# A change to a kernel

A Trainium2 kernel in raw Bass. Each change is traced through the code before it is run; then its result is given, and at the end why.

## The inputs

From the reference program:

~~~python
kernel_name = 'mk_flamingo_gated_d1_seqx_r4_f7a218'
~~~

The reference program's inputs, by name, type and shape:

~~~text
x: float32 [16, 112, 256]
ctx_1024: float32 [16, 375, 256]
mask_BxS2_bk0: bool [16, 375]
g_xattn: float32 [1]
g_ffn: float32 [1]
L0_xattn_ln_x_w: float32 [256]
L0_xattn_ln_x_b: float32 [256]
L0_xattn_ln_l_w: float32 [256]
L0_xattn_ln_l_b: float32 [256]
L0_xattn_Wq: float32 [256, 512]
L0_xattn_Wkv: float32 [256, 1024]
L0_xattn_q_scale: float32 [64]
L0_xattn_k_scale: float32 [64]
L0_xattn_Wo: float32 [512, 256]
L0_xattn_ln_o_w: float32 [256]
L0_xattn_ln_o_b: float32 [256]
L0_ffn_Wg: float32 [256, 8]
L0_ffn_W1: float32 [8, 256, 1024]
L0_ffn_b1: float32 [8, 1024]
L0_ffn_W2: float32 [8, 1024, 256]
L0_ffn_b2: float32 [8, 256]
~~~

## The kernel

This version passes the check below. Parts that the changes do not touch are left out, as marked.

~~~python
from contextlib import ExitStack
import concourse.bass as bass
from concourse import mybir
ALU = mybir.AluOpType
ACT = mybir.ActivationFunctionType
AX = mybir.AxisListType
F32 = mybir.dt.float32
F32R = mybir.dt.float32r
BF16 = mybir.dt.bfloat16
F16 = mybir.dt.float16
I32 = mybir.dt.int32
U32 = mybir.dt.uint32
# ... lines 13 to 22 left out
    def __init__(self, half, par, batches, steady=False):
        self.half, self.par, self.steady = half, par, steady
# ... lines 25 to 35 left out
):
    B, S, D = x.shape
# ... lines 38 to 41 left out
    E, _, FF = W1.shape
    KD = D // P
    KI = INNER // P
    KF = FF // P
# ... lines 46 to 52 left out
    CAP = TOK * 2 // E
    ST = CAP // S
# ... lines 55 to 57 left out
    assert CP * R == M and ST * S == CAP and B * E == P and KEYS < 512
    tokens = nc.dram_tensor("tokens_scratch", [TOK, D], F32).ap()
    out_rows = out.rearrange("b t d -> (b t) d")
# ... lines 61 to 80 left out
    def wait_for(eng, sem, count):
        if isinstance(count, int) and count <= 0:
            return
        eng.wait_ge(sem, count)
    def run_slots(eng, do):
        for slot in FIRST:
            do(slot)
        with eng.Fori(*LOOP) as half:
# ... lines 89 to 92 left out
    with ExitStack() as stack:
        def sb(name, shape, dt=F32):
            return stack.enter_context(nc.sbuf_tensor(name, shape, dt))
        def ps(name, shape, dt=F32):
            return stack.enter_context(nc.psum_tensor(name, shape, dt))
        def sem(name):
            return stack.enter_context(nc.semaphore(name))
        diff = sb("diff", [P, P], I32)
        same = sb("same", [P, P], I32)
# ... lines 102 to 109 left out
        raw2 = sb("raw2", [P, KF * D])
        wg = sb("wg", [P, KD, E])
# ... lines 112 to 115 left out
        b1_rows = sb("b1_rows", [E * KF, P])
        b1T = sb("b1T", [P, E * KF])
        b2_all = sb("b2_all", [S, E, D])
        logits = sb("logits", [S, B * E])
        x1 = sb("x1", [S, 2, D])
        x2 = sb("x2", [S, 2, D])
        carry = sb("carry", [S, P, 5], BF16)
        ids_i = sb("ids_i", [S, B * E], I32)
        tok_i = sb("tok_i", [S, B * E], I32)
        slots_i = sb("slots_i", [S, CAP], I32)
# ... lines 126 to 181 left out
        tied = sb("tied", [S, B * E])
        score = sb("score", [P, S])
        fold = sb("fold", [P, S], I32)
        key = sb("key", [P, S], I32)
        half_i = sb("half_i", [P, 2, S], I32)
        hi_f = sb("hi_f", [P, S])
        lo_f = sb("lo_f", [P, S])
        hit = sb("hit", [P, TRIES, S])
        cand = sb("cand", [P, TRIES])
        ahead = sb("ahead", [P, TRIES])
        tries = sb("tries", [P, TRIES])
        step = sb("step", [P, TRIES])
        passed = sb("passed", [P, 1])
        reached = sb("reached", [P, TRIES])
        count = sb("count", [P, TRIES], BF16)
        bound = sb("bound", [P, 1])
        need = sb("need", [P, 1])
        earlier = sb("earlier", [P, 1])
        gt_b = sb("gt_b", [P, S], BF16)
        eq_b = sb("eq_b", [P, S], BF16)
        eq_count = sb("eq_count", [P, 1], BF16)
        gt_count = sb("gt_count", [P, 1], BF16)
        first_eq = sb("first_eq", [P, S])
        chosen = sb("chosen", [P, S], BF16)
        chosen_count = sb("chosen_count", [P, 1])
        before_c = sb("before_c", [P, P], BF16)
        eqT = sb("eqT", [S, P], BF16)
        chosenT = sb("chosenT", [S, P], BF16)
        place = sb("place", [S, P])
        sig = sb("sig", [S, P])
        rest = sb("rest", [S, P])
        onehot = sb("onehot", [S, B, CAP], BF16)
        carry_e = sb("carry_e", [S, 2, B, 5], BF16)
        idx_f = sb("idx_f", [S, ST])
        idx = sb("idx", [S, 2, ST], I32)
        gate_s = sb("gate_s", [S, ST])
        gate_v = sb("gate_v", [S, 2, ST])
        ex = sb("ex", [S, 2, ST, D])
        exT = sb("exT", [P, 2, KD, CAP], F32R)
        w1 = sb("w1", [P, 2, 2, KD, FF], F32R)
        w2 = sb("w2", [P, 2, 2, KF, D], F32R)
        hid = sb("hid", [P, 2, CAP])
        hidT = sb("hidT", [P, 2, KF, CAP], F32R)
        y_b = sb("y_b", [S, ST, D])
        y = sb("y", [S, 2, ST, D])
        bankS = ps("bankS", [P, 2, 512])
        bankP = ps("bankP", [P, 512])
        bankT = [ps("bankT0", [P, 512]), ps("bankT1", [P, 512])]
        bankK = ps("bankK", [P, 512])
        bankV = ps("bankV", [P, 512])
        bankO = ps("bankO", [P, 512])
        bankY = (bankK, bankV)
        bankX = (bankP, bankT[0])
        raw_in = [sem("raw_in0"), sem("raw_in1")]
        res_in = [sem("res_in0"), sem("res_in1")]
        small_in = sem("small_in")
        qk_in = sem("qk_in")
        wkv_in, wq_in, wo_in = sem("wkv_in"), sem("wq_in"), sem("wo_in")
        mask_in = sem("mask_in")
        x1_out = [sem("x1_out0"), sem("x1_out1")]
        x2_out = [sem("x2_out0"), sem("x2_out1")]
        w1_in, w2_in = sem("w1_in"), sem("w2_in")
        rows_in = sem("rows_in")
        ex_in = [sem("ex_in0"), sem("ex_in1")]
        y_out = [sem("y_out0"), sem("y_out1")]
        iota_done = sem("iota_done")
        waited = sem("waited")
        def settle(eng):
            eng.sem_inc(waited, 1)
        const_done = sem("const_done")
        pool_set = sem("pool_set")
        tanh_done = sem("tanh_done")
        qk_done = sem("qk_done")
        stat_done, mv_done, rstd_done = sem("stat_done"), sem("mv_done"), sem("rstd_done")
        xn_done, z0_done = sem("xn_done"), sem("z0_done")
        stat2_done, mv2_done, rstd2_done, z0x_done = sem("stat2_done"), sem("mv2_done"), sem("rstd2_done"), sem("z0x_done")
        eps_done, eps2_done = sem("eps_done"), sem("eps2_done")
        zc_mul, zc_done, zl_mul, zl_done = sem("zc_mul"), sem("zc_done"), sem("zl_mul"), sem("zl_done")
        t_full, t_free = [sem("t_full0"), sem("t_full1")], [sem("t_free0"), sem("t_free1")]
        k_full, k_free = sem("k_full"), sem("k_free")
        kn_done = sem("kn_done")
        sq_done, ss_done, max_done, rn_done = sem("sq_done"), sem("ss_done"), sem("max_done"), sem("rn_done")
        v_full, v_free = sem("v_full"), sem("v_free")
        nm_done = sem("nm_done")
        s_full, neg_done, exp_done = sem("s_full"), sem("neg_done"), sem("exp_done")
        p_full, p_free = sem("p_full"), sem("p_free")
        pv_done = sem("pv_done")
        rden_done, on_done = sem("rden_done"), sem("on_done")
        wo_full, wo_stat, wo_mv, wo_eps, wo_rstd, wo_free = (
            sem(n) for n in ("wo_full", "wo_stat", "wo_mv", "wo_eps", "wo_rstd", "wo_free"))
        yw_done, yb_done, x1_done = sem("yw_done"), sem("yb_done"), sem("x1_done")
        g_stat, g_mv, g_eps, g_rstd, x2_done = (sem(n) for n in ("g_stat", "g_mv", "g_eps", "g_rstd", "x2_done"))
        t_high = sem("t_high")
        w_high, w_low = sem("w_high"), sem("w_low")
        v_step = sem("v_step")
        score_full = sem("score_full")
        counted, totalled = sem("counted"), sem("totalled")
        eqT_full, eqT_copied, prefix_full = sem("eqT_full"), sem("eqT_copied"), sem("prefix_full")
# ... lines 280 to 285 stand in the diff
        ext_high = sem("ext_high")
        h_full, h_free, hid_done = sem("h_full"), sem("h_free"), sem("hid_done")
        hid_high = sem("hid_high")
        w1_high, w1_low, w2_high, w2_low = sem("w1_high"), sem("w1_low"), sem("w2_high"), sem("w2_low")
        carry_done = sem("carry_done")
        y_full, y_free, y_done = sem("y_full"), sem("y_free"), sem("y_done")
        v_exp, gate_sum = sem("v_exp"), sem("gate_sum")
        N_SMALL = 7
        block = stack.enter_context(nc.Block())
        wkv_raw = raw1[:, :].rearrange("p (k n) -> p k n", k=KD)
        wq_raw = raw2[:, 0:KD * INNER].rearrange("p (k n) -> p k n", k=KD)
        wo_raw = raw2[:, KD * INNER:KD * INNER + KI * D].rearrange("p (k n) -> p k n", k=KI)
        def pieces(n, width, flat=False):
            if flat:
                return lambda bank: bank[:, 0:n * width]
            return lambda bank: bank[:, 0:n * width].rearrange("p (c k) -> p c k", c=n)
        def products(out, lhs, rhs, first, last):
            for n, (a, b) in enumerate(((0, 0), (0, 1), (1, 0))):
                mm = nc.tensor.matmul(out, lhs(a), rhs(b), start=first and n == 0, stop=last and n == 2)
            return mm
        @block.sync
        def _(sp):
            def load_raw(slot, k):
                b, par, n = slot.at(k)
                wait_for(sp, z0_done, b - 1)
                wait_for(sp, xn_done, b - 1)
                sp.dma_start(ctx_in[:, par, :, :], ctx_1024[b].rearrange("(p r) d -> p r d", r=R)).then_inc(raw_in[par], 16)
                sp.dma_start(x_in[:, par, :], x[b]).then_inc(raw_in[par], 16)
            def load_res(slot, k):
                b, par, n = slot.at(k)
                wait_for(sp, x1_done, b - 1)
# ... lines 317 to 359 left out
            sp.dma_start(raw2[:, :].rearrange("p (k n) -> p k n", k=KF), W2[0].rearrange("(k p) n -> p k n", p=P)).then_inc(w2_in, 16)
            with sp.Fori(LOOP[0], LOOP[1] - 1) as half:
# ... lines 362 to 365 left out
            def load_expert(e):
# ... lines 367 to 369 left out
                sp.dma_start(raw2[:, :].rearrange("p (k n) -> p k n", k=KF), W2[e].rearrange("(k p) n -> p k n", p=P)).then_inc(w2_in, 16)
            with sp.Fori(1, E) as e:
                load_expert(e)
        @block.gpsimd
        def _(pool):
# ... lines 375 to 378 left out
            nc.gpsimd.iota(ids_i[:, :], [[1, B], [0, E]], base=0, channel_multiplier=0)
            nc.gpsimd.iota(tok_i[:, :], [[0, B * E]], base=0, channel_multiplier=1).then_inc(iota_done, 1)
# ... lines 381 to 445 left out
                    nc.gpsimd.tensor_tensor(z[0:S, R, :], z0[0:S, R, :], lat_w[0:S, 0, :], ALU.mult).then_inc(zl_mul, 1)
                    wait_for(pool, zl_mul, b + 1)
                    nc.gpsimd.tensor_tensor(z[0:S, R, :], z[0:S, R, :], lat_w[0:S, 1, :], ALU.add).then_inc(zl_done, 1)
                if slot.tail:
                    b, par, n = slot.at(-1)
                    wait_for(pool, wo_free, b + 1)
                    wait_for(pool, const_done, 2)
                    wait_for(pool, x1_out[par], 16 * (n + 1))
                    nc.gpsimd.tensor_tensor(x1[:, par, :], y_o[:, :], o_w[0:S, 0, :], ALU.mult).then_inc(yw_done, 1)
                    wait_for(pool, yw_done, b + 1)
                    nc.gpsimd.tensor_tensor(x1[:, par, :], x1[:, par, :], o_w[0:S, 1, :], ALU.add).then_inc(yb_done, 1)
                    wait_for(pool, yb_done, b + 1)
                    wait_for(pool, res_in[par], 16 * (n + 1))
                    nc.gpsimd.tensor_tensor(x1[:, par, :], x1[:, par, :], x_res[:, par, :], ALU.add).then_inc(x1_done, 1)
            run_slots(pool, do)
            def gather(e, par, n):
                wait_for(pool, idx_done, e + 1)
                wait_for(pool, ext_full, 2 * (e - 1))
                settle(pool)
                for t in range(ST):
                    nc.gpsimd.indirect_dma_start(
                        ex[:, par, t, :], None, tokens[:, :],
                        bass.IndirectOffsetOnAxis(ap=idx[:, par, t:t + 1], axis=0),
                        bounds_check=TOK - 1).then_inc(ex_in[par], 16)
            def scatter(e, par, n):
                wait_for(pool, y_done, e + 1)
                if par:
                    wait_for(pool, y_out[0], 16 * ST * (n + 1))
                else:
                    wait_for(pool, y_out[1], 16 * ST * n)
                settle(pool)
                for t in range(ST):
                    nc.gpsimd.indirect_dma_start(
                        out_rows[:, :], bass.IndirectOffsetOnAxis(ap=idx[:, par, t:t + 1], axis=0),
                        y[:, par, t, :], None, bounds_check=TOK - 1,
                        compute_op=ALU.add).then_inc(y_out[par], 16)
            def lows(e, par):
                wait_for(pool, w1_high, e + 1)
                nc.gpsimd.tensor_tensor(w1[:, par, 1, :, :].rearrange("p k n -> p (k n)"), raw1[:, :],
                                        w1[:, par, 0, :, :].rearrange("p k n -> p (k n)").bitcast(F32),
                                        ALU.subtract).then_inc(w1_low, 1)
                wait_for(pool, w2_high, e + 1)
                nc.gpsimd.tensor_tensor(w2[:, par, 1, :, :].rearrange("p k n -> p (k n)"), raw2[:, :],
                                        w2[:, par, 0, :, :].rearrange("p k n -> p (k n)").bitcast(F32),
                                        ALU.subtract).then_inc(w2_low, 1)
# ... lines 491 to 496 stand in the diff
            for par in range(2):
# ... lines 498 to 512 stand in the diff
        def _(act):
            act.wait_ge(wkv_in, 16)
            nc.scalar.activation(wkv[:, 0, :, :], wkv_raw, ACT.Copy).then_inc(w_high, 1)
            act.wait_ge(wq_in, 16)
            nc.scalar.activation(wq[:, 0, :, :], wq_raw, ACT.Copy).then_inc(w_high, 1)
            def small_products():
                act.wait_ge(small_in, 16 * N_SMALL)
                nc.scalar.activation(tanhs[:, :], gains[:, :], ACT.Tanh).then_inc(tanh_done, 1)
                act.wait_ge(wo_in, 16)
                nc.scalar.activation(wo[:, 0, :, :], wo_raw, ACT.Copy).then_inc(w_high, 1)
            def empty_t(slot, name, dst, cols):
                bank = t_bank_of(name)
                wait_for(act, t_full[bank], t_number(slot, name))
                nc.scalar.activation(dst, cols(bankT[bank]), ACT.Copy).then_inc(t_free[bank], 1)
            def high_t(slot, name, dst, cols, **kw):
                bank = t_bank_of(name)
                wait_for(act, t_full[bank], t_number(slot, name))
                nc.scalar.activation(dst, cols(bankT[bank]), ACT.Copy, **kw).then_inc(t_high, 1)
            def take_k(slot, m):
                b, _, _ = slot.at(1)
                rows = KR if m < KT else S
                wait_for(act, k_full, 5 * b + m + 1)
                wait_for(act, ss_done, 5 * b + (m - 1 if m else 0))
                nc.scalar.activation(sq[0:rows, m % 2, :], bankK[0:rows, 0:INNER], ACT.Square).then_inc(sq_done, 1)
                wait_for(act, kn_done, 5 * b + (m - 2 if m < 2 else m - 1 if m < KT else 0))
                nc.scalar.activation(kraw[0:rows, m % 2 if m < KT else 2, :], bankK[0:rows, 0:INNER], ACT.Copy).then_inc(k_free, 1)
            def empty_v(slot, t):
                b, par, _ = slot.at(1)
                wait_for(act, v_full, KT * b + t + 1)
                nc.scalar.activation(V[0:KR, par, t, :], bankV[0:KR, 0:INNER], ACT.Copy).then_inc(v_free, 1)
            def empty_k(slot, t):
# ... lines 544 to 553 left out
            def empty_p(n, h):
                wait_for(act, p_full, n)
                wait_for(act, pv_done, n - 2)
                nc.scalar.activation(pT[0:KR, h % 2, :, :],
                                     bankP[0:KR, 0:KT * S].rearrange("p (t s) -> p t s", t=KT),
                                     ACT.Copy).then_inc(p_free, 1)
            def do(slot):
                if not slot.steady and slot.s == 0:
                    small_products()
                for h in range(H):
# ... lines 564 to 587 left out
                    if h == 4 and slot.gate:
                        b, _, _ = slot.at(-2)
                        empty_t(slot, "gate", logits[:, bass.ds(b * E, E)], lambda bank: bank[0:S, 0:E])
# ... lines 591 to 601 left out
                            take_k(slot, 0)
                            empty_v(slot, 0)
                        if h == 2:
                            empty_v(slot, 1)
                        if h == 3:
                            empty_k(slot, 0)
                        if h == 4:
                            empty_k(slot, 1)
                        if h == 6:
                            empty_v(slot, 2)
                        if h == 7:
                            empty_v(slot, 3)
            run_slots(act, do)
            for bank in range(2):
                act.wait_ge(t_free[bank], T_ALL[bank])
            nc.scalar.activation(sig[:, :], logits[:, :], ACT.Sigmoid).then_inc(sig_done, 1)
            def highs(e, par):
                wait_for(act, w1_in, 16 * (e + 1))
                wait_for(act, h_full, KF * (e - 1))
                nc.scalar.activation(w1[:, par, 0, :, :].rearrange("p k n -> p (k n)"), raw1[:, :], ACT.Copy).then_inc(w1_high, 1)
                wait_for(act, w2_in, 16 * (e + 1))
                wait_for(act, y_full, 2 * (e - 1))
                nc.scalar.activation(w2[:, par, 0, :, :].rearrange("p k n -> p (k n)"), raw2[:, :], ACT.Copy).then_inc(w2_high, 1)
            def high_ex(e):
                for kc in range(KD):
                    wait_for(act, ext_full, 2 * e + kc + 1)
                    nc.scalar.activation(exT[:, 0, kc, :], bankX[kc][:, 0:CAP], ACT.Copy).then_inc(ext_high, 1)
            def hidden(e):
                for f in range(KF):
                    wait_for(act, h_full, KF * e + f + 1)
                    wait_for(act, hid_done, KF * e + f - 1)
# ... lines 633 to 638 stand in the diff
            highs(1, 1)
            with act.Fori(0, E // 2 - 1) as n:
                for par in range(2):
                    high_ex(2 * n + 1 + par)
                    hidden(2 * n + 1 + par)
                    highs(2 * n + 2 + par, par)
            high_ex(E - 1)
            hidden(E - 1)
        @block.vector
        def _(dve):
            dve.wait_ge(iota_done, 1)
            nc.vector.tensor_scalar(ident[:, :], diff[:, :], float(P), None, ALU.is_equal)
            nc.vector.tensor_scalar(same[:, :], diff[:, :], E - 1, None, ALU.bitwise_and).then_inc(v_step, 1)
            nc.vector.memset(nm[:, :, M:KEYS], 0.0)
            nc.vector.memset(nm[:, :, KEYS:KP], MASKED)
            nc.vector.memset(xT[:, :, :, KEYS:KP].bitcast(F32), 0.0)
            nc.vector.memset(ones_b[:, :], 1.0)
            nc.vector.tensor_scalar(upto[:, :], diff[:, :], float(P), None, ALU.is_ge)
            nc.vector.tensor_scalar(before_e[:, :], diff[:, :], float(P), None, ALU.is_gt).then_inc(const_done, 1)
            n_steps = [1]
            def link(ins):
                n_steps[0] += 1
                ins.then_inc(v_step, 1)
                dve.wait_ge(v_step, n_steps[0])
            dve.wait_ge(v_step, 1)
            link(nc.vector.tensor_scalar(same_e[:, :], same[:, :], 0.0, None, ALU.is_equal))
            link(nc.vector.tensor_tensor(before_e[:, :], before_e[:, :], same_e[:, :], ALU.mult))
            link(nc.vector.tensor_copy(ident_b[:, :], ident[:, :]))
            dve.wait_ge(iota_done, 2)
            nc.vector.tensor_copy(slots16[:, :], slots_i[:, :])
            nc.vector.tensor_copy(carry[:, :, 0], ids_i[:, :])
            link(nc.vector.tensor_copy(carry[:, :, 1], tok_i[:, :]))
# ... lines 671 to 682 left out
            def norm_rows(slot):
# ... lines 684 to 686 left out
                nc.vector.tensor_scalar(xn[:, :], x_in[:, par, :], mean_var[0:S, R, 0:1], rstd[0:S, R:R + 1],
                                        ALU.subtract, ALU.mult).then_inc(xn_done, 1)
                for r in range(R):
                    last = nc.vector.tensor_scalar(z0[0:CP, r, :], ctx_in[:, par, r, :], mean_var[0:CP, r, 0:1],
                                                   rstd[0:CP, r:r + 1], ALU.subtract, ALU.mult)
# ... lines 692 to 700 left out
            def norm_end(slot):
# ... lines 702 to 704 left out
                nc.vector.tensor_scalar(z0[0:S, R, :], xn[:, :], mean_var2[0:S, 0:1], rstd2[0:S, :],
                                        ALU.subtract, ALU.mult).then_inc(z0x_done, 1)
# ... lines 707 to 727 left out
            def mask_row(slot):
                b, par, _ = slot.at(1)
                wait_for(dve, mask_in, 16)
                nc.vector.tensor_scalar(nm[:, par, 0:M].rearrange("s (r p) -> s r p", r=R),
                                        mask8[:, bass.ds(b * M, M)].rearrange("s (p r) -> s r p", r=R),
# ... lines 733 to 760 left out
            def out_norm(slot):
# ... lines 762 to 764 left out
                nc.vector.tensor_scalar(y_o[:, :], bankV[0:S, 0:D], mv_o[:, 0:1], rstd_o[:, :],
                                        ALU.subtract, ALU.mult).then_inc(wo_free, 1)
# ... lines 767 to 773 left out
            def gate_norm(slot):
# ... lines 775 to 777 left out
                nc.vector.tensor_scalar(x2[:, par, :], x1[:, par, :], mv_g[:, 0:1], rstd_g[:, :],
                                        ALU.subtract, ALU.mult).then_inc(x2_done, 1)
            def low_t(slot, name, dst, cols, high, scale=None):
                bank = t_bank_of(name)
                wait_for(dve, t_high, high_number(slot, name))
                if scale is None:
                    nc.vector.tensor_tensor(dst, cols(bankT[bank]), high.bitcast(F32), ALU.subtract).then_inc(t_free[bank], 1)
                else:
                    nc.vector.scalar_tensor_tensor(out=dst, in0=cols(bankT[bank]), scalar=scale, in1=high.bitcast(F32),
                                                   op0=ALU.mult, op1=ALU.subtract).then_inc(t_free[bank], 1)
# ... lines 788 to 805 left out
            for n, (parts, raw) in enumerate(((wkv, wkv_raw), (wq, wq_raw))):
                dve.wait_ge(w_high, n + 1)
                nc.vector.tensor_tensor(parts[:, 1, :, :], raw, parts[:, 0, :, :].bitcast(F32), ALU.subtract).then_inc(w_low, 1)
            def small_products():
# ... lines 810 to 813 left out
                nc.vector.tensor_tensor(wo[:, 1, :, :], wo_raw, wo[:, 0, :, :].bitcast(F32), ALU.subtract).then_inc(w_low, 1)
# ... lines 815 to 880 left out
            link(nc.vector.tensor_copy(score[:, :], bankT[1][:, 0:S]))
            bits = score[:, :].bitcast(I32)
            link(nc.vector.tensor_scalar(fold[:, :], bits, 31, 0x7FFFFFFF, ALU.arith_shift_right, ALU.bitwise_and))
            link(nc.vector.tensor_tensor(key[:, :], bits, fold[:, :], ALU.bitwise_xor))
            nc.vector.tensor_scalar(half_i[:, 0, :], key[:, :], 16, None, ALU.arith_shift_right)
            link(nc.vector.tensor_scalar(half_i[:, 1, :], key[:, :], 0xFFFF, None, ALU.bitwise_and))
            nc.vector.tensor_scalar(hi_f[:, :], half_i[:, 0, :], HI_UNIT, None, ALU.mult)
            link(nc.vector.tensor_copy(lo_f[:, :], half_i[:, 1, :]))
            def search(values, start, unit, base):
# ... lines 890 to 893 left out
                link(nc.vector.memset(step[:, :], top))
                first = n_steps[0]
                with dve.Fori(0, BITS // 4) as i:
# ... lines 897 to 908 left out
                        dve.wait_ge(v_step, first + 4 * i + 2 * m + 1)
                        nc.vector.scalar_tensor_tensor(out=cand[:, :], in0=step[:, :], scalar=passed[:, :], in1=ahead[:, :],
                                                       op0=ALU.mult, op1=ALU.add)
                        nc.vector.tensor_scalar(step[:, :], step[:, :], 0.25, None, ALU.mult).then_inc(v_step, 1)
                        dve.wait_ge(v_step, first + 4 * i + 2 * m + 2)
                n_steps[0] = first + BITS
            search(hi_f[:, :], -2.0 ** (BITS - 1) * HI_UNIT, HI_UNIT, 0)
            link(nc.vector.tensor_scalar(bound[:, :], cand[:, 0:1], -0.25 * HI_UNIT, None, ALU.add))
            link(nc.vector.scalar_tensor_tensor(out=lo_f[:, :], in0=hi_f[:, :], scalar=bound[:, :], in1=lo_f[:, :],
                                                op0=ALU.subtract, op1=ALU.add))
            search(lo_f[:, :], 0.0, 1.0, BITS // 2)
            link(nc.vector.tensor_scalar(bound[:, :], cand[:, 0:1], -0.25, None, ALU.add))
            with nc.allow_low_precision(reason="counts up to 112 are exact"):
                nc.vector.tensor_scalar(eq_b[:, :], lo_f[:, :], bound[:, :], None, ALU.is_equal, ALU.add,
                                        accum_out=eq_count[:, :]).then_inc(eq_done, 1)
                nc.vector.tensor_scalar(gt_b[:, :], lo_f[:, :], bound[:, :], None, ALU.is_gt, ALU.add,
                                        accum_out=gt_count[:, :]).then_inc(eq_done, 1)
            dve.wait_ge(eqT_full, 1)
            nc.vector.tensor_copy(eqT[:, :], bankP[0:S, 0:P // 2].bitcast(BF16)).then_inc(eqT_copied, 1)
            dve.wait_ge(prefix_full, 1)
            link(nc.vector.tensor_copy(earlier[:, :], bankO[:, 1:2]))
            link(nc.vector.tensor_scalar(need[:, :], bankO[:, 0:1], -1.0, float(CAP), ALU.mult, ALU.add))
            link(nc.vector.tensor_scalar(first_eq[:, :], bankS[:, 0, 0:S], earlier[:, :], need[:, :], ALU.add, ALU.is_le))
            link(nc.vector.tensor_tensor(first_eq[:, :], first_eq[:, :], eq_b[:, :], ALU.mult))
            link(nc.vector.tensor_tensor(first_eq[:, :], first_eq[:, :], gt_b[:, :], ALU.add))
            link(nc.vector.tensor_scalar(chosen[:, :], first_eq[:, :], 1.0, None, ALU.mult, ALU.add,
                                         accum_out=chosen_count[:, :]))
            nc.vector.tensor_scalar(before_c[:, :], before_e[:, :], chosen_count[:, :], None, ALU.mult).then_inc(chosen_done, 1)
            dve.wait_ge(chosen_full, 1)
            link(nc.vector.tensor_copy(chosenT[:, :], bankP[0:S, 0:P // 2].bitcast(BF16)))
# ... lines 939 to 952 stand in the diff
                    "s (b e) c -> s b (e c)", e=E)[:, :, bass.ds(e * 5, 5)]).then_inc(carry_done, 1)
                for b in range(B):
                    last = nc.vector.tensor_scalar(onehot[:, b, :], slots16[:, :], place[:, bass.ds(b * E + e, 1)],
                                                   None, ALU.is_equal)
                    if b % HOT == HOT - 1:
                        last.then_inc(hot_done, 1)
            def lows_ex(e):
                for kc in range(KD):
                    wait_for(dve, ext_high, 2 * e + kc + 1)
                    nc.vector.tensor_tensor(exT[:, 1, kc, :], bankX[kc][:, 0:CAP], exT[:, 0, kc, :].bitcast(F32),
                                            ALU.subtract).then_inc(ext_free, 1)
            def split_hidden(e):
                for f in range(KF):
                    wait_for(dve, h_free, KF * e + f + 1)
                    wait_for(dve, y_full, 2 * e)
                    nc.vector.tensor_copy(hidT[:, 0, f, :], hid[:, f % 2, :]).then_inc(hid_high, 1)
                    wait_for(dve, hid_high, KF * e + f + 1)
                    nc.vector.tensor_tensor(hidT[:, 1, f, :], hid[:, f % 2, :], hidT[:, 0, f, :].bitcast(F32),
                                            ALU.subtract).then_inc(hid_done, 1)
            def ids(e, par, n):
                wait_for(dve, id_full, e + 1)
                wait_for(dve, y_out[par], 16 * ST * n)
                got = bankO[0:S, 0:8 * ST].rearrange("s (t c) -> s t c", c=8)
                nc.vector.tensor_copy(idx_f[:, :], got[:, :, 1])
                nc.vector.tensor_copy(gate_s[:, :], got[:, :, 2]).then_inc(v_exp, 1)
                wait_for(dve, v_exp, 2 * e + 1)
                nc.vector.scalar_tensor_tensor(out=idx[:, par, :], in0=got[:, :, 0], scalar=float(S), in1=idx_f[:, :],
                                               op0=ALU.mult, op1=ALU.add).then_inc(idx_done, 1)
                nc.vector.tensor_tensor(gate_s[:, :], got[:, :, 3], gate_s[:, :], ALU.add).then_inc(v_exp, 1)
                wait_for(dve, v_exp, 2 * e + 2)
                nc.vector.tensor_tensor(gate_v[:, par, :], got[:, :, 4], gate_s[:, :], ALU.add).then_inc(gate_sum, 1)
                wait_for(dve, gate_sum, 2 * e + 1)
                nc.vector.tensor_scalar(gate_v[:, par, :], gate_v[:, par, :], tanhs[0:S, 1:2], None, ALU.mult).then_inc(gate_sum, 1)
            def results(e, par, n):
                wait_for(dve, y_done, e)
                for half in range(2):
                    wait_for(dve, y_full, 2 * e + half + 1)
                    nc.vector.tensor_tensor(y_b[:, 2 * half:2 * half + 2, :],
                                            bankY[half][0:S, 0:2 * D].rearrange("s (t d) -> s t d", t=2),
                                            b2_all[:, bass.ds(e, 1), :].to_broadcast([S, 2, D]), ALU.add).then_inc(y_free, 1)
                wait_for(dve, y_free, 2 * e + 2)
                wait_for(dve, gate_sum, 2 * e + 2)
# ... lines 995 to 1026 stand in the diff
            def t_bank(slot, name):
                bank = t_bank_of(name)
                wait_for(pe, t_free[bank], t_number(slot, name) - 1)
                return bankT[bank], t_full[bank]
            def t_taken(slot, name):
                wait_for(pe, t_free[t_bank_of(name)], t_number(slot, name))
            def transpose_x(slot, kc):
                b, _, _ = slot.at(1)
                wait_for(pe, zc_done, b + 1)
                wait_for(pe, zl_done, b + 1)
                bank, full = t_bank(slot, f"xT{kc}")
                for r in range(R):
                    nc.tensor.transpose(bank[:, r * CP:(r + 1) * CP], z[0:CP, r, kc * P:(kc + 1) * P], ident[0:CP, 0:CP])
                nc.tensor.transpose(bank[:, M:KEYS], z[0:S, R, kc * P:(kc + 1) * P], ident[0:S, 0:S]).then_inc(full, 1)
            def keys(slot, t):
                b, _, _ = slot.at(1)
                for kc in range(KD):
                    t_taken(slot, f"xT{kc}")
                wait_for(pe, w_low, 1)
                wait_for(pe, k_free, 5 * b + t)
                for kc in range(KD):
                    last = products(bankK[0:KR, 0:INNER], lambda a: xT[:, a, kc, t * KR:(t + 1) * KR],
                                    lambda a: wkv[:, a, kc, 0:INNER], kc == 0, kc == KD - 1)
                last.then_inc(k_full, 1)
            def queries(slot):
                b, _, _ = slot.at(1)
                wait_for(pe, w_low, 2)
                wait_for(pe, k_free, 5 * b + KT)
                for kc in range(KD):
                    last = products(bankK[0:S, 0:INNER], lambda a: xT[:, a, kc, M:KEYS], lambda a: wq[:, a, kc, :],
                                    kc == 0, kc == KD - 1)
# ... lines 1058 to 1135 left out
            def gate_logits(slot):
# ... lines 1137 to 1139 left out
                for kc in range(KD):
                    last = nc.tensor.matmul(bank[0:S, 0:E], x2T[:, kc, :], wg[:, kc, :], start=(kc == 0), stop=(kc == KD - 1))
# ... lines 1142 to 1199 left out
            nc.tensor.transpose(bankT[1][:, 0:S], tied[:, :], ident[0:S, 0:S]).then_inc(score_full, 1)
            with pe.Fori(0, BITS) as i:
# ... lines 1202 to 1215 left out
            nc.tensor.transpose(bankT[1][:, 0:E * KF], b1_rows[:, :], ident[0:E * KF, 0:E * KF]).then_inc(b1_full, 1)
            def find(e, par):
                wait_for(pe, carry_done, e + 1)
                wait_for(pe, gate_sum, 2 * e)
                for b in range(B):
                    if b % HOT == 0:
                        wait_for(pe, hot_done, e * (B // HOT) + b // HOT + 1)
                    for t in range(ST):
                        last = nc.tensor.matmul(bankO[0:S, 8 * t:8 * t + 5], onehot[:, b, t * S:(t + 1) * S],
                                                carry_e[:, par, b, :], start=(b == 0 and t == 0), stop=(b == B - 1),
                                                skip_group_check=True)
                last.then_inc(id_full, 1)
            def transpose_ex(e, par, n):
                wait_for(pe, ex_in[par], 16 * ST * (n + 1))
                wait_for(pe, ext_free, 2 * e)
                for kc in range(KD):
                    for t in range(ST):
                        last = nc.tensor.transpose(bankX[kc][:, t * S:(t + 1) * S], ex[:, par, t, kc * P:(kc + 1) * P],
                                                   ident[0:S, 0:S])
                    last.then_inc(ext_full, 1)
            def expert_in(e, par, n):
                wait_for(pe, w1_low, e + 1)
                wait_for(pe, ext_free, 2 * (e + 1))
                for f in range(KF):
                    wait_for(pe, h_free, KF * e + f - 1)
                    for kc in range(KD):
                        last = products(bankS[:, f % 2, 0:CAP], lambda a: w1[:, par, a, kc, f * P:(f + 1) * P],
                                        lambda a: exT[:, a, kc, :], kc == 0, kc == KD - 1)
                    last.then_inc(h_full, 1)
            def expert_out(e, par, n):
                wait_for(pe, w2_low, e + 1)
                wait_for(pe, hid_done, KF * (e + 1))
                for half in range(2):
                    wait_for(pe, y_free, 2 * (e - 1) + half + 1)
                    for t in range(2):
                        rows = (2 * half + t) * S
                        for f in range(KF):
                            last = products(bankY[half][0:S, t * D:(t + 1) * D], lambda a: hidT[:, a, f, rows:rows + S],
# ... lines 1254 to 1274 stand in the diff
        'L0_ffn_b1', 'L0_ffn_W2', 'L0_ffn_b2']
_OUTS = [((16, 112, 256), 'float32')]
def kernel(**inputs):
    import numpy as _np
    import concourse.bacc as _bacc
    from concourse import mybir as _mybir
    from concourse.bass_utils import run_bass_kernel_spmd as _run
    nc = _bacc.Bacc("TRN2", target_bir_lowering=False, num_devices=1)
    arrays, args = {}, []
    for name in _INS:
        a = _np.ascontiguousarray(inputs[name])
        arrays[f"in_{name}_dram"] = a
        args.append(nc.dram_tensor(f"in_{name}_dram", a.shape, _mybir.dt.from_np(a.dtype), kind="ExternalInput").ap())
    for i, (shape, dtype) in enumerate(_OUTS):
        dt = _mybir.dt.from_np(_np.dtype(dtype))
        args.append(nc.dram_tensor(f"out_{i}_dram", shape, dt, kind="ExternalOutput").ap())
    flamingo_block_kernel(nc, *args)
    r = _run(nc, [arrays], core_ids=[0])
    got = tuple(r.results[0][f"out_{i}_dram"] for i in range(len(_OUTS)))
    return got[0]
~~~

## The check

Each version is built for the chip and then run in the instruction-level simulator with its race detector on. The run must end, and the outputs must be finite and agree with the reference within bounds. A version can fail by a data race, a semaphore race, a deadlock, NaN or inf, wrong values, a read of memory that it has not written, or a refusal by the build. The simulator fills memory that was never written with NaN and refuses most reads of bytes that still belong to an earlier tile.

## Change 1, to the kernel above

~~~diff
--- before.py
+++ after.py
@@ -280,6 +280,7 @@
         chosen_full, chosenT_copied, place_full = sem("chosen_full"), sem("chosenT_copied"), sem("place_full")
         tied_done, eq_done, chosen_done = sem("tied_done"), sem("eq_done"), sem("chosen_done")
         sig_done = sem("sig_done")
+        gates_step = sem("gates_step")
         b1_full, b1_done = sem("b1_full"), sem("b1_done")
         hot_done, id_full, idx_done = sem("hot_done"), sem("id_full"), sem("idx_done")
         ext_full, ext_free = sem("ext_full"), sem("ext_free")
@@ -491,6 +492,19 @@
             for bank in range(2):
                 pool.wait_ge(t_free[bank], T_ALL[bank])
             lows(0, 0)
+            steps = 0
+            for part in range(3):
+                if part == 0:
+                    pool.wait_ge(sig_done, 1)
+                    left = sig
+                else:
+                    pool.wait_ge(gates_step, steps)
+                    nc.gpsimd.tensor_tensor(rest[:, :], left[:, :], carry[:, :, 1 + part], ALU.subtract).then_inc(gates_step, 1)
+                    steps += 1
+                    pool.wait_ge(gates_step, steps)
+                    left = rest
+                nc.gpsimd.tensor_copy(carry[:, :, 2 + part], left[:, :]).then_inc(gates_step, 1)
+                steps += 1
             for par in range(2):
                 pool.wait_ge(x2_out[par], 16 * (B // 2 + 1))
             gather(0, 0, 0)
@@ -498,15 +512,22 @@
                 pool.wait_ge(x1_out[par], 16 * (B // 2 + 1))
             gather(1, 1, 0)
             lows(1, 1)
+            gather(2, 0, 1)
             scatter(0, 0, 0)
-            with pool.Fori(1, E // 2) as n:
-                gather(2 * n, 0, n)
-                lows(2 * n, 0)
+            lows(2, 0)
+            with pool.Fori(1, E // 2 - 1) as n:
+                gather(2 * n + 1, 1, n)
                 scatter(2 * n - 1, 1, n - 1)
-                gather(2 * n + 1, 1, n)
                 lows(2 * n + 1, 1)
+                gather(2 * n + 2, 0, n + 1)
                 scatter(2 * n, 0, n)
-            scatter(E - 1, 1, E // 2 - 1)
+                lows(2 * n + 2, 0)
+            n = E // 2 - 1
+            gather(2 * n + 1, 1, n)
+            scatter(2 * n - 1, 1, n - 1)
+            lows(2 * n + 1, 1)
+            scatter(2 * n, 0, n)
+            scatter(2 * n + 1, 1, n)
             for par in range(2):
                 pool.wait_ge(y_out[par], 16 * ST * (E // 2))
         @block.scalar
@@ -633,6 +654,8 @@
                     nc.scalar.activation(hid[:, f % 2, :], bankS[:, f % 2, 0:CAP], ACT.Gelu,
                                          bias=b1T[:, bass.ds(e * KF + f, 1)]).then_inc(h_free, 1)
             highs(0, 0)
+            act.wait_ge(b1_full, 1)
+            nc.scalar.activation(b1T[:, :], bankT[1][:, 0:E * KF], ACT.Copy).then_inc(b1_done, 1)
             act.wait_ge(b1_done, 1)
             high_ex(0)
             hidden(0)
@@ -939,14 +962,7 @@
             nc.vector.tensor_copy(first_eq[0:S, 0:1], chosenT[:, 0:1]).then_inc(chosenT_copied, 1)
             dve.wait_ge(place_full, 1)
             link(nc.vector.tensor_tensor(place[:, :], bankS[0:S, 0, 0:P], chosenT[:, :], ALU.mult))
-            dve.wait_ge(sig_done, 1)
-            link(nc.vector.tensor_copy(carry[:, :, 2], sig[:, :]))
-            link(nc.vector.tensor_tensor(rest[:, :], sig[:, :], carry[:, :, 2], ALU.subtract))
-            link(nc.vector.tensor_copy(carry[:, :, 3], rest[:, :]))
-            link(nc.vector.tensor_tensor(rest[:, :], rest[:, :], carry[:, :, 3], ALU.subtract))
-            link(nc.vector.tensor_copy(carry[:, :, 4], rest[:, :]))
-            dve.wait_ge(b1_full, 1)
-            nc.vector.tensor_copy(b1T[:, :], bankT[1][:, 0:E * KF]).then_inc(b1_done, 1)
+            dve.wait_ge(gates_step, 5)
             def hot(e, par):
                 wait_for(dve, id_full, e)
                 nc.vector.tensor_copy(carry_e[:, par, :, :], carry[:, :, :].rearrange(
@@ -995,32 +1011,28 @@
                 for t in range(ST):
                     last = nc.vector.tensor_scalar(y[:, par, t, :], y_b[:, t, :], gate_v[:, par, t:t + 1], None, ALU.mult)
                 last.then_inc(y_done, 1)
-            def expert(e, par, n, last=False):
+            def expert(e, par, n, more=2):
                 split_hidden(e)
-                if not last:
+                if more:
                     lows_ex(e + 1)
+                if more > 1:
+                    hot(e + 2, par)
                 results(e, par, n)
+                if more > 1:
+                    ids(e + 2, par, n + 1)
             hot(0, 0)
             ids(0, 0, 0)
             hot(1, 1)
+            ids(1, 1, 0)
             lows_ex(0)
-            ids(1, 1, 0)
-            hot(2, 0)
-            expert(0, 0, 0)
+            for par in range(2):
+                expert(par, par, 0)
             with dve.Fori(1, E // 2 - 1) as n:
-                ids(2 * n, 0, n)
-                hot(2 * n + 1, 1)
-                expert(2 * n - 1, 1, n - 1)
-                ids(2 * n + 1, 1, n)
-                hot(2 * n + 2, 0)
-                expert(2 * n, 0, n)
+                for par in range(2):
+                    expert(2 * n + par, par, n)
             n = E // 2 - 1
-            ids(2 * n, 0, n)
-            hot(2 * n + 1, 1)
-            expert(2 * n - 1, 1, n - 1)
-            ids(2 * n + 1, 1, n)
-            expert(2 * n, 0, n)
-            expert(2 * n + 1, 1, n, last=True)
+            expert(2 * n, 0, n, more=1)
+            expert(2 * n + 1, 1, n, more=0)
         @block.tensor
         def _(pe):
             pe.wait_ge(const_done, 1)
@@ -1254,21 +1266,22 @@
                                             lambda a: w2[:, par, a, f, :], f == 0, f == KF - 1)
                     last.then_inc(y_full, 1)
             find(0, 0)
+            find(1, 1)
             transpose_ex(0, 0, 0)
-            def expert(e, par, n, more=True):
-                if more:
-                    find(e + 1, 1 - par)
+            def expert(e, par, n, more=2):
                 expert_in(e, par, n)
                 if more:
                     transpose_ex(e + 1, 1 - par, n + par)
                 expert_out(e, par, n)
+                if more > 1:
+                    find(e + 2, par)
             for par in range(2):
                 expert(par, par, 0)
             with pe.Fori(1, E // 2 - 1) as n:
                 for par in range(2):
                     expert(2 * n + par, par, n)
-            expert(E - 2, 0, E // 2 - 1)
-            expert(E - 1, 1, E // 2 - 1, more=False)
+            expert(E - 2, 0, E // 2 - 1, more=1)
+            expert(E - 1, 1, E // 2 - 1, more=0)
 _INS = ['x', 'ctx_1024', 'mask_BxS2_bk0', 'g_xattn', 'g_ffn', 'L0_xattn_ln_x_w', 'L0_xattn_ln_x_b',
         'L0_xattn_ln_l_w', 'L0_xattn_ln_l_b', 'L0_xattn_Wq', 'L0_xattn_Wkv', 'L0_xattn_q_scale',
         'L0_xattn_k_scale', 'L0_xattn_Wo', 'L0_xattn_ln_o_w', 'L0_xattn_ln_o_b', 'L0_ffn_Wg', 'L0_ffn_W1',
~~~

### Trace

1. The hunks, in order.
- Hunk 1 adds semaphore `gates_step`.
- Hunk 2, Pool: splits the gates into `carry[:, :, 2..4]` through `rest`, counting on `gates_step`.
- Hunk 3, Pool: reorders `gather`, `lows` and `scatter`. `gather(2, 0, 1)` now stands before `scatter(0, 0, 0)`, and the loop becomes `Fori(1, E // 2 - 1)`. It touches `ex`, `idx`, `y`, `ex_in`, `y_out`, `w1_low` and `w2_low`.
- Hunk 4, ACT: copies `b1T` from `bankT[1]` and increments `b1_done`.
- Hunk 5, DVE: drops the gate split and the `b1T` copy, and waits on `gates_step` 5.
- Hunk 6, DVE: `expert` now runs `hot(e + 2)` and `ids(e + 2, par, n + 1)`.
- Hunk 7, PE: `find(1, 1)` moves up front, and `find(e + 2, par)` moves to the end of each expert.

2. Sizes. The output is (16, 112, 256), so B = 16, S = 112, D = 256. `B * E == P` gives E = 8. TOK is 1792, so CAP = 1792 * 2 / 8 = 448 and ST = 448 / 112 = 4. One gather or scatter raises its semaphore by 4 * 16 = 64.

3. Gate split on Pool. Does every read follow its write?
- Part 0 waits on `sig_done` 1 and copies `sig` into column 2. Count 1.
- Part 1 waits for 1, subtracts `carry[:, :, 1 + part]`, which is column 2, from `sig` into `rest` (2), waits for 2, and copies to column 3 (3).
- Part 2 waits for 3, subtracts column 3 from `rest` (4), waits for 4, and copies to column 4 (5).
The operands are all SBUF, which the Pool engine may access; the Trainium skill bars it from PSUM. Its warning that consecutive Pool instructions do not order the Q7 cores is met by the waits. DVE's `dve.wait_ge(gates_step, 5)` equals the total. Columns 0 and 1 are written by DVE earlier and are different bytes. This place holds.

4. Can Pool reach the split? It first runs `lows(0, 0)`, which needs `w1_high` 1 and `w2_high` 1. ACT gives those in `highs(0, 0)`, which follows the Sigmoid on its queue and precedes its new wait on `b1_full`. Pool therefore reaches the split without needing DVE's later work.

5. `b1T` on ACT. PE's `transpose(bankT[1][:, 0:E * KF], ...)` increments `b1_full`. ACT waits on it, copies, increments `b1_done` to 1, and then waits for that before `hidden(0)` uses `b1T` as a bias. `bankX` is `(bankP, bankT[0])`, so `transpose_ex` does not write `bankT[1]` beside this read. ACT may read PSUM. Any PE wait before the b1 transpose is in left-out lines; the removed DVE copy was the last printed DVE read of that bank after `score`. Nothing adverse shows here.

6. PE and DVE prologue.
- DVE: `hot(0,0)` gives `carry_done` 1. `ids(0,0,0)` needs `id_full` 1 and gives `idx_done` 1 and `gate_sum` 2. `hot(1,1)` waits for `id_full` 1, so `onehot` is free, and gives `carry_done` 2. `ids(1,1,0)` needs `id_full` 2 and gives `idx_done` 2 and `gate_sum` 4.
- PE: `find(0,0)` needs `carry_done` 1. `find(1,1)` needs `carry_done` 2 and `gate_sum` 2, so `bankO` has been read before it is overwritten. Then comes `transpose_ex(0,0,0)`, needing `ex_in[0]` 64.
- Pool: `gather(0,0,0)` waits for `idx_done` 1, `gather(1,1,0)` for `idx_done` 2. Both are met.

7. Expert 0, first half. ACT's `high_ex(0)` and DVE's `lows_ex(0)` bring `ext_free` to 2, PE runs `expert_in(0)`, ACT `hidden(0)`, DVE `split_hidden(0)`. PE's `transpose_ex(1,1,0)` needs `ex_in[1]` 64, which is met. ACT runs `highs(1,1)`, so Pool's `lows(1,1)` can finish. DVE's `lows_ex(1)` follows `high_ex(1)`. `hot(2, 0)` waits for `id_full` 2, met by `find(1,1)`, and gives `carry_done` 3.

8. Expert 0, second half. PE's `expert_out(0)` gives `y_full` 2. `results(0, 0, 0)` waits for `y_done` 0 and `gate_sum` 2, then gives `y_done` 1. PE's `find(2,0)` needs `carry_done` 3 and `gate_sum` 4, both present, and brings `id_full` to 3. DVE then reaches `ids(2, 0, 1)`, from `ids(e + 2, par, n + 1)`.

9. What does `ids(2, 0, 1)` wait for? `wait_for(dve, id_full, e + 1)` is 3, met. Then `wait_for(dve, y_out[par], 16 * ST * n)` is `y_out[0]` >= 16 * 4 * 1 = 64. The count is positive, so the early return in `wait_for` does not drop it. Among the printed lines only `scatter` increments `y_out`, and 64 on `y_out[0]` takes the whole of `scatter(0,0,0)`.

10. Where is Pool? After `lows(1, 1)` it issues `gather(2, 0, 1)`, whose first line is `wait_for(pool, idx_done, e + 1)`: `idx_done` >= 3. That semaphore is raised once per `ids` call. `ids(0)` and `ids(1)` make 2, and the third increment lies inside `ids(2, 0, 1)`, after its `y_out[0]` wait. `scatter(0, 0, 0)` is the next call after this gather on Pool's in-order queue.

11. Is there another source for either count? `idx_done` is incremented only on the `scalar_tensor_tensor` in `ids`. The printed SP code adds nothing to `y_out`. `scatter(0,0,0)` cannot be issued ahead of Pool's blocked wait. The old order had `scatter(0, 0, 0)` before `gather(2n, 0, n)` at n = 1, so the wait in `ids` was met there. Now DVE waits on Pool's scatter 0, and Pool waits on DVE's ids 2. The cycle closes on every schedule.

12. Remaining places, briefly. Coverage is complete: gathers 0 to 7, lows 0 to 7, scatters 0 to 7, with loop trips n = 1, 2 and the tail at n = 3. PE finds run 0 to 7, the last being `find(7,1)` in `expert(5)`. The same inverted pair recurs in the loop: `gather(3, 1, 1)` stands before `scatter(1, 1, 0)`, while `ids(3, 1, 1)` waits for `y_out[1]` 64.

13. Weighing. The gate split, the `b1T` move and the `find` reordering hold as traced. The certain fault is the cycle of steps 9 to 11, met at expert 0 with `idx_done` at 2 and `y_out[0]` at 0. No race was seen before that point. The forecast is that the run stops with Pool and DVE waiting on each other.

Verdict before the run: it deadlocks (chance of passing: 3 in 100).

### Result

The version deadlocked.

~~~text
DeadlockException: Deadlock detected!
simulate(): machine quiescent with 46 timeline(s) still parked — deadlock:
  core 0 I-3228: parked on SemWait { wait: SyncWait { sync_type: semaphore, id: 119, ant_name: Some("y_out0"), wait_mode: sem_ge_imm, wait_value: Some(64), wait_reg: None }, receive_overhead_ns: 7 }
  core 0 I-6095: parked on SemWait { wait: SyncWait { sync_type: semaphore, id: 205, ant_name: Some("h_free"), wait_mode: sem_ge_imm, wait_value: Some(11), wait_reg: None }, receive_overhead_ns: 29 }
[cut]
~~~

## Trying a fix

Steps 9 to 11 found this: `y_out0` at 64 is the wait in `ids(2, 0, 1)`, behind which `idx_done` 3 never comes. `h_free` 11 is likely PE, starved in turn. The list is cut. Each scatter must precede the same parity's next gather, in loop and tail too.

~~~diff
--- before.py
+++ after.py
@@ -513,17 +513,17 @@
             gather(1, 1, 0)
             lows(1, 1)
+            scatter(0, 0, 0)
             gather(2, 0, 1)
-            scatter(0, 0, 0)
             lows(2, 0)
             with pool.Fori(1, E // 2 - 1) as n:
+                scatter(2 * n - 1, 1, n - 1)
                 gather(2 * n + 1, 1, n)
-                scatter(2 * n - 1, 1, n - 1)
                 lows(2 * n + 1, 1)
+                scatter(2 * n, 0, n)
                 gather(2 * n + 2, 0, n + 1)
-                scatter(2 * n, 0, n)
                 lows(2 * n + 2, 0)
             n = E // 2 - 1
+            scatter(2 * n - 1, 1, n - 1)
             gather(2 * n + 1, 1, n)
-            scatter(2 * n - 1, 1, n - 1)
             lows(2 * n + 1, 1)
             scatter(2 * n, 0, n)
~~~

`scatter(0, 0, 0)` needs only `y_done` 1, which `results(0, 0, 0)` gives before `ids(2, 0, 1)` waits. Its 64 on `y_out[0]` then frees `ids`, and `idx_done` 3 frees the gather. Later pairs repeat this, and the tail orders scatter 5 before gather 7. All counts and buffers stay. The remaining risk is a race hidden behind the stop, or a wait in the left-out SP lines; neither seems probable. Chance of passing: 88 in 100.

The patched version passed the check.

The run confirms that the cycle is gone at every parity pair and that no second fault shows; the patched version was not run on a chip. The patch cures the fault. It gives up issuing a gather ahead of the scatter two experts earlier: written out, Pool's order of gathers, lows and scatters is again that of the kernel before the change, while the gate split, the `b1T` move and the new places of `find`, `hot` and `ids` stay. "Each scatter must precede" holds while `idx` has two slots and the scatter reads its rows from `idx`. `scatter(0, 0, 0)` and `gather(2, 0, 1)` both read `idx[:, 0, :]`, with different contents, so dropping the wait on `y_out[par]` in `ids` would let the scatter use the wrong rows. One way to keep the gather ahead is a further slot for `idx`, with the waits and the slot choices fitted to it.

## Why change 1 failed

The rule comes from the code: on two in-order queues, each wait stands ahead of the only increment that the other needs, so no schedule satisfies both. In the earlier passing kernel the same wait stood in `ids`, but `scatter(0, 0, 0)` preceded `gather(2 * n, 0, n)` at n = 1.

A chip would hang too (not run): the Trainium skill's page "Debugging Trainium Hangs" lists unsatisfiable semaphore waits as a cause.

The trace in hindsight. Steps 9 to 11 decided it and hold. Recounted: one scatter gives 4 * 16 = 64, `idx_done` stops at 2, and the finds, gathers, lows and scatters each cover 0 to 7.

Steps 5 and 7 leaned on unprinted lines, for PE's work before the `b1_full` transpose and for the expert weight loads. The patched version keeps the gate split, the `b1T` move and the `find` order, so its pass supports them together in the simulator, though none was tested alone. The recurrence at `gather(3, 1, 1)` of step 12 was never reached in the failing run; the swap in the loop removes it.

To carry over. When a prefetch is moved ahead of a consumer on one in-order queue, follow the prefetch's wait to its incrementing engine and check whether that engine first waits on the consumer just overtaken, here through reuse of `idx`.
